# A change to a kernel

A Trainium2 kernel in raw Bass. Each change is traced through the code before it is run; then its result is given, and at the end why.

## The inputs

From the reference program:

~~~python
kernel_name = 'mk_conv_preact_d4_conv_nchw256_e988b3'
~~~

The reference program's inputs, by name, type and shape:

~~~text
x: float32 [4, 256, 64, 64]
L0_conv_conv_w: float32 [256, 256]
L0_conv_bn1_g: float32 [256]
L0_conv_bn1_b: float32 [256]
L0_conv_bn1_m: float32 [256]
L0_conv_bn1_v: float32 [256]
L0_conv_dw_w: float32 [256, 1, 3, 3]
L0_conv_dw_b: float32 [256]
L0_conv_dwbn_g: float32 [256]
L0_conv_dwbn_b: float32 [256]
L0_conv_dwbn_m: float32 [256]
L0_conv_dwbn_v: float32 [256]
L0_conv_off_w: float32 [72, 256]
L0_conv_off_b: float32 [72]
L0_conv_mask_w: float32 [36, 256]
L0_conv_mask_b: float32 [36]
L0_conv_inproj_w: float32 [256, 256]
L0_conv_inproj_b: float32 [256]
L0_conv_outproj_w: float32 [256, 256]
L0_conv_outproj_b: float32 [256]
L0_conv_bn2_g: float32 [256]
L0_conv_bn2_b: float32 [256]
L0_conv_bn2_m: float32 [256]
L0_conv_bn2_v: float32 [256]
L0_conv_se_down_w: float32 [64, 256]
L0_conv_se_down_b: float32 [64]
L0_conv_se_up_w: float32 [256, 64]
L0_conv_se_up_b: float32 [256]
L0_conv_fc1_w: float32 [1024, 256]
L0_conv_fc1_b: float32 [1024]
L0_conv_fc2_w: float32 [256, 1024]
L0_conv_fc2_b: float32 [256]
L1_conv_base_kernel: float32 [8, 32, 32, 3, 3]
L1_conv_ap_w1: float32 [64, 256]
L1_conv_ap_b1: float32 [64]
L1_conv_ap_w2: float32 [8, 64]
L1_conv_ap_b2: float32 [8]
L1_conv_meta_w1: float32 [64, 256]
L1_conv_meta_b1: float32 [64]
L1_conv_meta_w2: float32 [256, 64]
L1_conv_meta_b2: float32 [256]
L2_conv_w_qkv: float32 [1536, 256]
L2_conv_w_out: float32 [256, 512]
L2_conv_b_out: float32 [256]
L2_conv_gamma: float32 [256]
L2_conv_beta: float32 [256]
L3_conv_w_hw: float32 [64, 4, 3, 3]
L3_conv_b_hw: float32 [64]
L3_conv_s_hw: float32 []
L3_conv_w_w: float32 [64, 4, 1, 11]
L3_conv_b_w: float32 [64]
L3_conv_s_w: float32 []
L3_conv_w_h: float32 [64, 4, 11, 1]
L3_conv_b_h: float32 [64]
L3_conv_s_h: float32 []
~~~

## The kernel

This version passes the check below. Parts that the changes do not touch are left out, as marked.

~~~python
from contextlib import ExitStack
import concourse.bass as bass
from concourse import mybir
ALU = mybir.AluOpType
ACT = mybir.ActivationFunctionType
AX_X = mybir.AxisListType.X
F32 = mybir.dt.float32
F16 = mybir.dt.float16
U32 = mybir.dt.uint32
B, C, H, W = 4, 256, 64, 64
P = 128
KC = C // P
HW = H * W
CHUNK = 512
ROWS = CHUNK // W
CHUNKS = HW // CHUNK
PAIRS = CHUNKS // 2
SUBS = CHUNK // P
TILES = HW // P
G, K2 = 4, 9
GC = C // G
PTS = G * K2
CORNERS = 4
DIL = 6
FC = 4 * C // P
HEADS, DH = 8, 64
HID = HEADS * DH
KH = HID // P
CG = 32
# ... lines 30 to 37 left out
HALFP = HW // 2
# ... lines 39 to 48 left out
START = 2
OBUFS = 3
HALF = TILES // 2
# ... lines 52 to 76 left out
R_SIZE = R_ME2 + C
Q_Q, Q_K, Q_V, Q_O = 0, KC * HID, 2 * KC * HID, 3 * KC * HID
Q_SIZE = Q_O + KH * C
WA_SIZE = R_SIZE + KC * K2 * P
WB_SIZE = Q_SIZE + 3 * 1024 + 512
assert A_SIZE <= WA_SIZE and F_SIZE <= WB_SIZE
class Own:
    def __init__(self, eng, sem):
        self.eng, self.sem, self.n, self.at, self.k = eng, sem, 0, 0, 0
    def enter(self, it, per):
        self.at, self.per, self.k = it * per, per, 0
# ... lines 88 to 90 left out
        self.at, self.k = 0, 0
    def link(self, ins):
        self.k += 1
        ins.then_inc(self.sem, 1)
        self.eng.wait_ge(self.sem, self.at + (self.n + self.k))
    def settle(self):
        self.n, self.k = self.n + self.k, 0
def network_kernel(nc, x, par, wa, wr, wf, wq, w3, out):
    ctx = ExitStack()
    with ctx:
# ... lines 101 to 105 left out
        def sem(name):
            if name not in sems:
                sems[name] = ctx.enter_context(nc.semaphore(name))
            return sems[name]
# ... lines 110 to 118 left out
        wa_sb = sb("wa_sb", [P, WA_SIZE])
# ... lines 120 to 125 left out
        img1 = sb("img1", [P, KC * HW])
        img2 = sb("img2", [P, IMG2])
        cb = sb("cb", [P, 4 * 1024])
        stats = sb("stats", [P, KC * CHUNKS * 6])
        ostats = sb("ostats", [P, KC * B * CHUNKS * 6])
        sm = sb("sm", [P, 504])
        PS = ctx.enter_context(nc.psum_tensor("PS", [P, 8, 512], F32))
        wps = PS[:, 7, 0:PTS * CORNERS]
        def v(name, k=None, rows=P):
            a, w = COL[name]
            return params[0:rows, a:a + w] if k is None else params[0:rows, a + k:a + k + 1]
# ... lines 137 to 149 left out
        a_hid, m_hid, ang, sin_c, cos_c, mod = small(1), small(1), small(2), small(2), small(2), small(2)
# ... lines 151 to 164 left out
        def terms(b, half):
            if b == 0:
                n = HALF * PTS
                slots = [img1[:, TILES * 3 * PTS + j * n:TILES * 3 * PTS + (j + 1) * n] for j in range(8)]
                at = TILES * 3 * PTS + 8 * n
# ... lines 170 to 178 left out
        i2 = [img2[:, j * 1024:(j + 1) * 1024] for j in range(9)]
        def seg(t, start, n):
            return t[:, bass.ds(start, n)]
        def chunk_of(t, k, c):
            return seg(t, c * CHUNK + k * HW, CHUNK)
        def padded(k, c, dy, dx):
            return seg(img2, c * (ROWS * YPITCH) + (k * YPLANE + dy * YPITCH + dx), ROWS * YPITCH)\
                .rearrange("p (r x) -> p r x", x=YPITCH)[:, :, 0:W]
# ... lines 187 to 195 left out
        wa_end = wa_sb[:, L3_TAPS * P:].bitcast(F16)
# ... lines 197 to 201 left out
        def pair_rows(s, j, form, part, d, dx):
            pitch, top, left = PAD_FORM[form]
            return seg(pads[j][form][part], s * (PAIR_ROWS * pitch) + ((top + d) * pitch + left + dx), PAIR_ROWS * pitch)\
                .rearrange("p (r x) -> p r x", x=pitch)[:, :, 0:W]
        def interior(form, late=0):
            pitch, top, left = PAD_FORM[form]
            at = (top + late) * pitch + left
            return padf[form][:, at:at + H // 2 * pitch].rearrange("p (r x) -> p r x", x=pitch)[:, :, 0:W]
# ... lines 210 to 213 left out
        def rows(ap):
            return ap.rearrange("p (r x) -> p r x", x=W)
        def wseg(region, a, n):
            return region[:, a:a + n]
        x_img = x.rearrange("b (k p) h w -> b p k (h w)", p=P)
        out_img = out.rearrange("b (k p) h w -> b p k (h w)", p=P)
        def done(eng, name, n):
# ... lines 221 to 226 stand in the diff
        store_sems = [f"{name}{h}" for name in ("y_stored", "t_stored", "o_stored") for h in range(2)] \
            + ["d_stored", "q_stored"]
        block = ctx.enter_context(nc.Block())
        ENG = ("sp", "pe", "act", "dve")
        class Barrier:
            def __init__(self, eng, me):
                self.eng, self.me, self.n = eng, me, 0
            def __call__(self):
                self.n += 1
                if self.me == "sp":
                    self.eng.sem_inc(sem("sp_phase"), 1)
                else:
                    self.eng.drain().then_inc(sem(self.me + "_phase"), 1)
                for e in ENG:
                    if e != self.me:
                        self.eng.wait_ge(sem(e + "_phase"), self.n)
        plan = [("A", 0, None)] + [("A", b, 0) for b in range(1, B)] + [("REST", None, 0)]
        for k in range(1, B):
            plan += [("F", k - 1, k), ("L1", k - 1, k), ("L2", k - 1, k)] + [("REST", None, k)] * (k < B - 1)
# ... lines 246 to 259 stand in the diff
                self.share = len(self.left)
            def give(self, part_of=1, whole=1):
                for _ in range(min(len(self.left), -(-self.share * part_of // whole))):
                    self.unit(*self.left.pop(0))
# ... lines 264 to 266 left out
            def ended(self, part, gi, turns=PAIRS):
                self.apart = True
                if gi is not None:
                    self.taken[gi] = self.taken.get(gi, 0) + TURNS[part] * turns
# ... lines 271 to 277 left out
            def rest(self, eng, gi, after=None):
                first = self.taken.get(gi, 0)
                if first < TILES:
                    with eng.Fori(0, TILES - first) as i:
                        for g in range(G):
                            self.unit(gi, i + first, g, 0)
                        if after:
                            after(gi, i + first, 1)
                self.taken[gi] = TILES
        @block.gpsimd
        def _(pool):
            def unit(b, t, g, stage, at):
                pool.wait_ge(sem("ring_free"), t * G + (b * TILES * G + g + 1))
                pool.sem_inc(sem("unit_begun"), 1)
# ... lines 292 to 297 left out
            def quad(b, i, last):
                for stage in range(2):
                    pool.wait_ge(sem("idx_staged"), i * 2 + (b * TILES // 2 + stage + 1))
                    for h in range(2):
                        t = i * 4 + (2 * stage + h)
                        for g in range(G):
                            if h == 1 and g == G - 1 and not (last and stage == 1):
                                pool.wait_ge(sem("ring_free"), t * G + (b * TILES * G + g + 1))
                                nc.gpsimd.tensor_copy(idx_stage[:, 1 - stage, :], seg(idx[:, b % 2, :], t * PTS + PTS, 2 * PTS))\
                                    .then_inc(sem("idx_staged"), 1)
                            unit(b, t, g, stage, h * PTS)
            for b in range(B):
# ... lines 310 to 316 left out
                first = 0
                if b == 0:
                    first = HALF // 4 - 1
                    with pool.Fori(0, first) as i:
                        quad(b, i, False)
                    pool.wait_ge(sem("idx_loaded"), 16)
                with pool.Fori(0, TILES // 4 - 1 - first) as i:
                    quad(b, i + first, False)
                quad(b, TILES // 4 - 1, True)
        @block.sync
# ... lines 327 to 332 stand in the diff
            barrier = Barrier(sp, "sp")
            loads = {"wa": 0, "wb": 0}
            def store_sums(b, first, n):
                for j in range(n):
                    t = first + j
# ... lines 338 to 343 left out
            def load_weights(b, half):
                part = slice(half * HALF * PTS * CORNERS, (half + 1) * HALF * PTS * CORNERS)
                sp.dma_start(wt[:, part], w_dram[b][:, part]).then_inc(sem(f"wt_loaded{half}"), 16)
# ... lines 347 to 349 left out
            def chunks(part, gi, body, last_body=None, sums_first=False):
                def turn(i, run, streaming=True):
                    if not sums_first:
                        run(i)
                    if gi is not None and streaming:
                        store_sums(gi, i * TURNS[part] + stream.taken.get(gi, 0), TURNS[part])
                    if sums_first:
                        run(i)
                turns = PAIRS - 1 if last_body else PAIRS
                with sp.Fori(0, turns) as i:
                    turn(i, body)
                if last_body:
                    turn(turns, last_body, part != "L2b")
                stream.ended(part, gi, turns if part == "L2b" else PAIRS)
            def A(b, gi):
                if b == 0:
                    sp.dma_start(params[:], par).then_inc(sem("par_loaded"), 16)
                for k in range(KC):
                    sp.dma_start(img1[:, k * HW:(k + 1) * HW], x_img[b][:, k, :]).then_inc(sem(f"x_loaded{k}"), 16)
# ... lines 369 to 373 left out
                if b == 0:
                    sp.wait_ge(sem("zeros"), 1)
                    pieces = [(t, first, slot) for t in tab for slot in range(2) for first in (slot * HW, slot * HW + W // 2)]
                    for (t, first, slot), name in zip(pieces, store_sems + ["pads_stored"] * (len(pieces) - len(store_sems))):
# ... lines 378 to 418 left out
                sp.dma_start(idx_dram[b], img1[:, 0:TILES * PTS].bitcast(U32)).then_inc(sem("w_stored"), 16)
# ... lines 420 to 425 left out
            def F(b, gi):
# ... lines 427 to 461 left out
            def L1(b, gi):
# ... lines 463 to 521 left out
            def L3():
# ... lines 523 to 531 left out
                def store(b, q, first, n):
                    for par in range(2):
                        dst = out[b][q * SC:(q + 1) * SC].rearrange("c (r two) x -> two c r x", two=2)[par]
                        src = x3[b % 2][par * SC:(par + 1) * SC, q * HALFP + first * W:q * HALFP + (first + n) * W]
                        sp.dma_start(dst[:, first:first + n, :], rows(src)).then_inc(sem(f"out_stored{q}"), 16)
# ... lines 537 to 576 left out
        def _(pe):
            barrier = Barrier(pe, "pe")
            count = {"wa": 0, "wb": 0, "gn": 0}
            def mm(o, l, r, start, stop, **kw):
                return nc.tensor.matmul(o, l, r, start=start, stop=stop, **kw)
# ... lines 582 to 584 left out
            def group_average():
                count["gn"] += 1
                pe.wait_ge(sem("gn_moments"), count["gn"])
                mm(PS[:, 6, 0:4], v("gavg"), ms, True, True).then_inc(sem("gn_grouped"), 1)
            def loop(body):
                with pe.Fori(0, PAIRS) as i:
                    body(i)
            def A(b):
                loaded("wa")
                conv = wseg(wa_sb, A_CONV, 512)
                inp, om = wseg(wa_sb, A_INP, 512), wseg(wa_sb, A_OM, 6 * PTS)
# ... lines 596 to 599 left out
                for oc in range(KC):
                    for k in range(KC):
                        last = mm(PS[:, 6, oc:oc + 1], conv[:, k * C + oc * P:k * C + (oc + 1) * P], gn_t[:, k:k + 1],
# ... lines 603 to 605 left out
                def a1(i):
                    for h in range(2):
                        n, c = i * 2 + (b * CHUNKS + h), i * 2 + h
                        room(pe, "aZ", n)
                        for oc in range(KC):
                            for k in range(KC):
                                last = mm(PS[:, 2 * h + oc, :], conv[:, k * C + oc * P:k * C + (oc + 1) * P],
                                          chunk_of(img1, k, c), k == 0, k == KC - 1)
                        last.then_inc(sem("aC"), 1)
# ... lines 615 to 624 stand in the diff
                        last.then_inc(sem("aX"), 1)
                loop(a1)
                barrier()
                def depthwise(c, h):
                    for tap in range(K2):
                        last = mm(rows(PS[:, 2 * h, :]), wseg(wa_sb, A_DW + tap * P, P),
                                  padded(0, c, tap // 3, tap % 3), tap == 0, tap == K2 - 1)
                    last.then_inc(sem("dD"), 1)
                def a2(i, last_pair=False):
                    for h in range(2):
                        n, c = i * 2 + (b * CHUNKS + h), i * 2 + h
                        if not last_pair:
                            done(pe, "dZ", n)
                            depthwise(c + 2, h)
                        done(pe, "dT", n)
                        room(pe, "dE", n)
                        for s in range(SUBS):
                            for k in range(KC):
                                last = mm(PS[:, 4 + h, s * 3 * PTS:(s + 1) * 3 * PTS],
# ... lines 644 to 653 left out
            def F(b):
                loaded("wb")
                outp, fc1, fc2 = wseg(wb_sb, F_OUT, 512), wseg(wb_sb, F_FC1, KC * 4 * C), wseg(wb_sb, F_FC2, FC * C)
                def f1(i):
                    for h in range(2):
                        n, m = i * 2 + (b * CHUNKS + h), i + b * PAIRS
                        pe.wait_ge(sem(f"fD{h}"), m * 16 + 16)
                        room(pe, "fC", n)
                        for k in range(KC):
                            for s in range(SUBS):
                                last = nc.tensor.transpose(PS[:, 2 * h + k, s * P:(s + 1) * P],
                                                           i2[h][:, s * C + k * P:s * C + (k + 1) * P], v("ident"))
                        last.then_inc(sem("fT"), 1)
# ... lines 667 to 676 stand in the diff
                barrier()
                pe.wait_ge(sem("se_mean"), b + 1)
                for k in range(KC):
                    last = mm(PS[0:64, 7, 0:1], wseg(wb_sb, F_DOWN, KC * 64)[:, k * 64:(k + 1) * 64], xmean[:, k:k + 1],
# ... lines 681 to 683 left out
                for oc in range(KC):
                    last = mm(PS[:, 6, oc:oc + 1], wb_sb[0:64, F_UP + oc * P:F_UP + (oc + 1) * P], s_hid[0:64, 0:1], True, True)
                last.then_inc(sem("se_products"), 1)
                pe.wait_ge(sem("se_gate"), b + 1)
                for hc in range(FC):
                    for k in range(KC):
                        last = mm(PS[:, 5, hc:hc + 1], fc1[:, k * 4 * C + hc * P:k * 4 * C + (hc + 1) * P], s_gc[:, k:k + 1],
# ... lines 691 to 693 left out
                def f2(i):
                    for h in range(2):
                        n, c = i * 2 + (b * CHUNKS + h), i * 2 + h
                        def up(q):
                            room(pe, "gB", n * 4 + q)
                            for j in range(2):
                                for k in range(KC):
                                    at = k * 4 * C + (2 * q + j) * P
                                    last = mm(PS[:, 2 * (q % 2) + j, :], fc1[:, at:at + P], chunk_of(img1, k, c),
                                              k == 0, k == KC - 1)
                            last.then_inc(sem("gH"), 1)
# ... lines 705 to 716 stand in the diff
                        up(1)
                        down(0)
                        up(2)
                        down(1)
# ... lines 721 to 723 left out
                loop(f2)
                barrier()
            def L1(b):
# ... lines 727 to 729 left out
                for j, at in enumerate((R_AP1, R_ME1)):
                    for k in range(KC):
                        last = mm(PS[0:64, 6, j:j + 1], wa_sb[:, at + k * 64:at + (k + 1) * 64], pooled[:, k:k + 1],
# ... lines 733 to 735 left out
                for j, (at, hid) in enumerate(((R_AP2, a_hid), (R_ME2, m_hid))):
                    for oc in range(KC):
                        last = mm(PS[:, 5, 2 * j + oc:2 * j + oc + 1], wa_sb[0:64, at + oc * P:at + (oc + 1) * P], hid[0:64, :],
# ... lines 739 to 741 left out
                def l1(i):
                    for h in range(2):
                        n, c = i * 2 + (b * CHUNKS + h), i * 2 + h
                        room(pe, "lX", n)
                        for k in range(KC):
                            for tap in range(K2):
                                at = R_SIZE + (k * K2 + tap) * P
# ... lines 749 to 755 stand in the diff
                group_average()
                barrier()
                wq_, wk_ = wseg(wb_sb, Q_Q, KC * HID), wseg(wb_sb, Q_K, KC * HID)
                wv_, wo_ = wseg(wb_sb, Q_V, KC * HID), wseg(wb_sb, Q_O, KH * C)
                kx = wseg(wb_sb, Q_SIZE, 1024)
                kxt, bd, mt = wseg(wb_sb, Q_SIZE + 1024, 1024), wseg(wb_sb, Q_SIZE + 3072, 512), wseg(wb_sb, Q_SIZE + 2048, 1024)
                E_, QS = img2[:, 2048:4096], img2[:, 4096:6144]
                def keys(n, h, first=False):
                    pe.wait_ge(sem("cXN"), n + 1)
                    if not first:
                        pe.wait_ge(sem("cQs"), n * 2)
                    for half in range(2):
                        for m in (2 * half, 2 * half + 1):
                            for k in range(KC):
                                last = mm(PS[:, m, :], wk_[:, k * HID + m * P:k * HID + (m + 1) * P],
                                          i2[h][:, k * CHUNK:(k + 1) * CHUNK], k == 0, k == KC - 1)
                        last.then_inc(sem("cK"), 1)
                def la(i, last_pair=False):
                    for h in range(2):
                        n = i * 2 + (b * CHUNKS + h)
                        xn = i2[h]
# ... lines 777 to 779 left out
                        for s in range(SUBS):
                            for k in range(KC):
                                last = nc.tensor.transpose(PS[:, s // 2, (s % 2) * C + k * P:(s % 2) * C + (k + 1) * P],
                                                           xn[:, k * CHUNK + s * P:k * CHUNK + (s + 1) * P], v("ident"))
                        last.then_inc(sem("cX"), 1)
                        for half in range(2):
# ... lines 786 to 789 left out
                                pe.wait_ge(sem("cXT"), n + 1)
                            for s in (2 * half, 2 * half + 1):
                                for k in range(KC):
                                    last = mm(PS[:, (s + 2) % 4, :], xn[:, k * CHUNK + s * P:k * CHUNK + (s + 1) * P],
# ... lines 794 to 806 stand in the diff
                            for m in range(KH):
                                last = mm(PS[:, 4 + m // 2, (m % 2) * C:(m % 2 + 1) * C], et[:, m * P:(m + 1) * P],
                                          cb[:, s * C:(s + 1) * C],
                                          s == 0 and m % 2 == 0, s == SUBS - 1, skip_group_check=True)
# ... lines 811 to 819 left out
                        for half in range(2):
                            if not final:
                                pe.wait_ge(sem("cE"), n * 2 + (3 + half))
                            for m in (2 * half, 2 * half + 1):
                                for s in range(SUBS):
                                    last = nc.tensor.transpose(PS[:, m, s * P:(s + 1) * P],
                                                               QS[:, s * HID + m * P:s * HID + (m + 1) * P], v("ident"))
                            last.then_inc(sem("cQT"), 1)
                keys(b * CHUNKS, 0, first=True)
# ... lines 829 to 833 left out
                for k in range(KC):
                    for m in range(KH):
# ... lines 836 to 862 left out
            def L3():
                flat = PS[:].rearrange("p a n -> p (a n)")
                def average(b):
                    pe.wait_ge(sem("e_moments"), b + 1)
                    mm(PS[:, 7, 0:2 * SETS], v("gavg2"), e_ms, True, True).then_inc(sem("e_grouped"), 1)
# ... lines 868 to 898 left out
        def _(act):
            barrier = Barrier(act, "act")
            count = {"gn": 0}
            def A_(o, i, f, **kw):
                return nc.scalar.activation(o, i, f, **kw)
            def loop(func, body):
                nc.scalar.preload_act_table(func)
                with act.Fori(0, PAIRS) as i:
                    body(i)
# ... lines 908 to 911 left out
            def A(b):
# ... lines 913 to 976 left out
            def F(b):
# ... lines 978 to 1007 left out
            def L1(b):
# ... lines 1009 to 1022 left out
                for k in range(KC):
                    last = A_(img2[:, k * YPLANE:(k + 1) * YPLANE].rearrange("p (r x) -> p r x", x=YPITCH)[:, 1:H + 1, 1:W + 1],
                              rows(img1[:, k * HW:(k + 1) * HW]), ACT.Identity, bias=gn_t[:, k:k + 1], scale=gn_s[:, k:k + 1])
                barrier()
                barrier()
            def L2(b):
                deviation()
                barrier()
                E_, QS, QC = img2[:, 2048:4096], img2[:, 4096:6144], img2[:, 6144:8192]
                def normalised(c, h):
                    for k in range(KC):
                        last = A_(i2[h][:, k * CHUNK:(k + 1) * CHUNK], chunk_of(img1, k, c), ACT.Identity,
                                  bias=gn_t[:, k:k + 1], scale=gn_s[:, k:k + 1])
                    last.then_inc(sem("cXN"), 1)
                def exponentials(n):
                    act.wait_ge(sem("cS"), n + 1)
                    for half in range(2):
                        act.wait_ge(sem("cM"), n * 2 + (1 + half))
                        A_(kalpha[:, 2 * half:2 * half + 2], kdif[:, 2 * half:2 * half + 2], ACT.Exp)
                        for m in (2 * half, 2 * half + 1):
                            last = A_(E_[:, m * CHUNK:(m + 1) * CHUNK], PS[:, m, :], ACT.Exp, bias=kneg[:, m:m + 1],
                                      accum_out=esum[:, m:m + 1])
                        last.then_inc(sem("cE"), 1)
                def la(i, last_pair=False):
                    for h in range(2):
                        n, c = i * 2 + (b * CHUNKS + h), i * 2 + h
# ... lines 1049 to 1057 stand in the diff
                        if not last_pair:
                            normalised(c + 2, h)
                        if not (last_pair and h == 1):
                            exponentials(n + 1)
                        act.wait_ge(sem("q_stored"), n * 16 + 16)
                        for half in range(2):
                            act.wait_ge(sem("cQT"), n * 2 + (2 + half))
                            A_(QC[:, half * 1024:(half + 1) * 1024], PS[:, 2 * half:2 * half + 2, :].rearrange("p m n -> p (m n)"),
                               ACT.Copy).then_inc(sem("cQC"), 1)
# ... lines 1067 to 1076 left out
                A_(kxt, PS[:, 0:2, :].rearrange("p m n -> p (m n)"), ACT.Copy).then_inc(sem("kxt_ready"), 1)
                act.wait_ge(sem("ctx_products"), b * 3 + 3)
                A_(mt, PS[:, 3:5, :].rearrange("p m n -> p (m n)"), ACT.Copy)
                barrier()
                def lb(i):
                    for h in range(2):
                        n, m_, c = i * 2 + (b * CHUNKS + h), i + b * PAIRS, i * 2 + h
                        done(act, "bP", n)
# ... lines 1085 to 1093 left out
            def L3():
# ... lines 1095 to 1097 left out
                def scaled(b):
                    for q in range(SETS):
                        m = b * SETS + q
                        act.wait_ge(sem(f"e_o{m % OBUFS}"), 16 * (m // OBUFS + 1))
                        at = q % 2 * KC + q // 2
                        A_(obuf[m % OBUFS], obuf[m % OBUFS], ACT.Identity, bias=obn4[:, SETS + at:SETS + at + 1], scale=obn4[:, at:at + 1])\
                            .then_inc(sem("eB"), 1)
                def normalised(b):
# ... lines 1106 to 1108 left out
                    for form in range(3):
# ... lines 1110 to 1119 left out
                        A_(pads[b % 2][form][0], padf[form], ACT.Copy).then_inc(sem("eP"), 1)
# ... lines 1121 to 1137 left out
        def _(dve):
# ... lines 1139 to 1146 left out
            def unit(b, t, g, j):
                if g == 0:
                    if stream.apart:
                        vec.tensor_copy(wps, seg(wt, t * (PTS * CORNERS), PTS * CORNERS)).then_inc(sem("wt_moved"), 1)
                        dve.wait_ge(sem("wt_moved"), t + (b * TILES + 1))
                    else:
                        dve.sem_inc(sem("wt_moved"), 1)
# ... lines 1154 to 1171 left out
            def chunks(part, gi, per, body, last_body=None, sums_first=False):
                if gi is not None:
                    weights_for(gi, part != "F1")
                turns = PAIRS - 1 if last_body else PAIRS
                own.settle()
                with dve.Fori(0, turns) as i:
                    own.enter(i, per)
                    stream.begin(part, gi, i)
                    if sums_first:
                        stream.finish()
                    body(i)
                    stream.finish()
                own.leave(turns)
                if last_body:
                    stream.begin(part, None if part == "L2b" else gi, turns)
                    last_body(turns)
                    stream.finish()
                stream.ended(part, gi, turns if part == "L2b" else PAIRS)
# ... lines 1190 to 1247 left out
            def A(b, gi):
# ... lines 1249 to 1255 left out
                moments_from(stats)
# ... lines 1257 to 1260 left out
                for k in range(KC):
                    w_ = wa_sb[:, A_CONV + k * C:A_CONV + (k + 1) * C]
# ... lines 1263 to 1265 left out
                def a1(i):
                    for h in range(2):
                        n = i * 2 + (b * CHUNKS + h)
                        stream.give(1, 4)
                        done(dve, "aZ", n)
                        leaky(ych[h], ych[h]).then_inc(sem("aY"), 1)
                    for h in range(2):
                        n, m = i * 2 + (b * CHUNKS + h), i + b * PAIRS
# ... lines 1274 to 1280 stand in the diff
                barrier()
                OM = img1[:, 0:TILES * 3 * PTS]
                def depthwise(i, streaming=True):
                    for tap in range(K2):
                        w_ = v("dw_taps", tap)
                        for h in range(2):
                            acc, src = rows(dwacc[h]), padded(1, i * 2 + h, tap // 3, tap % 3)
                            if tap == 0:
# ... lines 1289 to 1291 left out
                        if tap < K2 - 1:
                            link(last)
                        if streaming and tap % 4 == 3:
                            stream.give(1, 16)
                    last.then_inc(sem("dW"), 1)
                def a2(i, last_pair=False):
                    for h in range(2):
                        n = i * 2 + (b * CHUNKS + h)
                        done(dve, "dZ", n)
# ... lines 1301 to 1304 left out
                    for h in range(2):
                        n, c = i * 2 + (b * CHUNKS + h), i * 2 + h
                        done(dve, "dO", n)
                        vec.tensor_tensor(seg(OM, c * (SUBS * 3 * PTS), SUBS * 3 * PTS).rearrange("p (s c) -> p s c", s=SUBS),
# ... lines 1309 to 1312 left out
                def index(half):
# ... lines 1314 to 1320 left out
                    part = slice(t0 * PTS, (t0 + n) * PTS)
# ... lines 1322 to 1350 left out
                    if b == 0:
                        if half == 1:
                            dve.wait_ge(sem("idx_made"), 2)
                            dve.sem_inc(sem("idx_loaded"), 16)
# ... lines 1355 to 1372 left out
                if b == 0:
# ... lines 1374 to 1387 left out
                    for j in range(2):
                        dve.sem_inc(sem(f"wt_loaded{j}"), 16)
                    barrier()
                    return
                chunks("A2", gi, K2 - 1, a2, lambda i: a2(i, True))
# ... lines 1393 to 1395 left out
            def F(b, gi):
                loaded("wb")
                def f1(i):
                    for h in range(2):
                        n, m, c = i * 2 + (b * CHUNKS + h), i + b * PAIRS, i * 2 + h
                        if h == 0:
                            stream.give(1, 2)
# ... lines 1403 to 1409 stand in the diff
                        last.then_inc(sem("fR"), 1)
                        stream.give(1, 4)
                chunks("F1", gi, 0, f1, sums_first=b == B - 1)
                if b == B - 1:
# ... lines 1414 to 1432 left out
                for k in range(KC):
                    w_ = wb_sb[:, F_FC1 + k * 4 * C:F_FC1 + (k + 1) * 4 * C]
# ... lines 1435 to 1437 left out
                def f2(i):
                    for h in range(2):
                        n, m, c = i * 2 + (b * CHUNKS + h), i + b * PAIRS, i * 2 + h
                        for q in range(4):
                            done(dve, "gZ", n * 4 + q)
                            room(dve, "gD", n * 4 + q)
                            for j in range(2):
                                half = slice(j * CHUNK, (j + 1) * CHUNK)
                                last = vec.scalar_tensor_tensor(out=i2[6 + q % 2][:, half], in0=PS[:, 2 * (q % 2) + j, :],
                                                                scalar=fb[:, 2 * q + j:2 * q + j + 1],
                                                                in1=i2[4 + q % 2][:, half], op0=ALU.add, op1=ALU.max)
                            last.then_inc(sem("gB"), 1)
                            stream.give(1, 8)
# ... lines 1451 to 1457 stand in the diff
                        dve.wait_ge(sem(f"gXl{h}"), m * 16 + 16)
                        for oc in range(KC):
                            last = vec.tensor_tensor(chunk_of(img1, oc, c), i2[8][:, oc * CHUNK:(oc + 1) * CHUNK],
                                                     i2[2 + h][:, oc * CHUNK:(oc + 1) * CHUNK], ALU.add)
                        last.then_inc(sem("gX"), 1)
                        done(dve, "gX", n)
                        for k in range(KC):
                            vec.bn_stats(seg(stats, c * 6 + k * 48, 6), chunk_of(img1, k, c))
                chunks("F2", gi, 2, f2)
                barrier()
            def L1(b, gi):
                clear_borders()
                moments_from(stats)
# ... lines 1471 to 1483 left out
                link(vec.tensor_scalar(mod, mz, 1.0, None, ALU.add))
                link(vec.reciprocal(mod, mod))
# ... lines 1486 to 1512 left out
                acc = cb[:, KC * K2 * K2:KC * K2 * (K2 + CG)].rearrange("p (k t o) -> p k t o", k=KC, t=K2)
                prod = cb[:, KC * K2 * (K2 + CG):KC * K2 * (K2 + 2 * CG)].rearrange("p (k t o) -> p k t o", k=KC, t=K2)
                base = wseg(wa_sb, R_BASE, KC * K2 * CG).rearrange("p (k t o) -> p k t o", k=KC, t=K2)
                lt4 = lt.rearrange("p (k t o) -> p k t o", k=KC, t=K2)
                for n in range(K2):
                    dst = acc if n == 0 else prod
                    for k in range(KC):
                        last = vec.tensor_tensor(dst[:, k], base[:, k, n, :].unsqueeze(1).to_broadcast([P, K2, CG]),
                                                 cf[:, n, k * K2:(k + 1) * K2].unsqueeze(2).to_broadcast([P, K2, CG]), ALU.mult)
# ... lines 1522 to 1524 left out
                for q in range(P // CG):
                    r_ = slice(q * CG, (q + 1) * CG)
# ... lines 1527 to 1529 left out
                def l1(i):
                    for h in range(2):
                        n, c = i * 2 + (b * CHUNKS + h), i * 2 + h
                        stream.give(1, 4)
                        done(dve, "lC", n)
                        for k in range(KC):
                            last = vec.scalar_tensor_tensor(out=chunk_of(img1, k, c), in0=PS[:, 2 * h + k, :], scalar=mod[:, k:k + 1],
                                                            in1=chunk_of(img1, k, c), op0=ALU.mult, op1=ALU.add)
                        last.then_inc(sem("lX"), 1)
                        done(dve, "lX", n)
# ... lines 1540 to 1546 stand in the diff
                bd = wseg(wb_sb, Q_SIZE + 3072, 512)
                loaded("wb")
                vec.memset(kmax, -3.0e38)
                vec.memset(ksum, 0.0)
                vec.memset(kx, 0.0)
                vec.memset(bd, 0.0)
                moments_from(stats)
                barrier()
                QS = img2[:, 4096:6144]
                def maximum(n):
                    for half in range(2):
                        s2 = slice(2 * half, 2 * half + 2)
# ... lines 1559 to 1566 left out
                def la(i, last_pair=False):
                    for h in range(2):
# ... lines 1569 to 1582 left out
                        for s in range(SUBS):
                            part = slice(s * HEADS, (s + 1) * HEADS)
# ... lines 1585 to 1628 left out
            def quantise():
                loaded("wa")
                at = 0
# ... lines 1632 to 1639 left out
            def L3():
# ... lines 1641 to 1688 left out
                def finish(b, half, form):
                    for i in range(2):
                        k = b * 12 + half * 6 + form * 2 + i
                        dve.wait_ge(sem("eC"), k + 1)
                        at = (form + 1) * HALFP + (half * 2 + i) * CHUNK
# ... lines 1694 to 1730 left out
def _lay_out(i):
# ... lines 1732 to 1768 left out
    tap = np.arange(K2)
# ... lines 1770 to 1822 left out
~~~

## The check

Each version is built for the chip and then run in the instruction-level simulator with its race detector on. The run must end, and the outputs must be finite and agree with the reference within bounds. A version can fail by a data race, a semaphore race, a deadlock, NaN or inf, wrong values, a read of memory that it has not written, or a refusal by the build. The simulator fills memory that was never written with NaN and refuses most reads of bytes that still belong to an earlier tile.

## Change 1, to the kernel above

~~~diff
--- before.py
+++ after.py
@@ -221,6 +221,14 @@
             eng.wait_ge(sem(name), n + (START + 1))
         def room(eng, name, n):
             eng.wait_ge(sem(name), n + 1)
+        def packed(n):
+            return START + (B - 1) * CHUNKS + n
+        def turned_half(b, s, half):
+            return PS[:, 6 + (s % 2 if b == B - 1 else 0), half * 256:(half + 1) * 256]
+        def half_turned(n, s, half):
+            return n * 8 + s * 2 + half + 1
+        def half_copied(n, s, half):
+            return n * 8 + s * 2 + half + 5
         two_deep = ["aZ", "aY", "aC", "aP", "aX", "aXE", "dZ", "dT", "dD", "dO", "dE",
                     "fT", "fC", "fO", "fR", "gH", "gZ", "gB", "gD", "gX", "lC", "lX",
                     "cKs", "cET", "cQC", "bP", "bO", "bS"]
@@ -246,14 +254,20 @@
         plan += [("F", B - 1, B - 1), ("L1", B - 1, None), ("L2", B - 1, None), ("L3", None, None)]
         TURNS = {"A1": 1, "A2": 1, "F1": 1, "F2": 2, "L1": 2, "L2a": 2, "L2b": 1,
                  "L1 last": 1}
-        APART = ("A2", "L1", "L1 last", "L2b")
+        APART = ("A1", "A2", "F1", "F2", "L1", "L1 last", "L2a", "L2b")
+        def deep(phase, b):
+            return b == (0 if phase == "A" else B - 1)
+        def pair(phase, b, h):
+            return 6 if h and deep(phase, b) else 4
+        def emptied(eng, name, phase, b, n):
+            eng.wait_ge(sem(name), n + (1 if deep(phase, b) else START))
         class Stream:
             def __init__(self, unit, turned=None):
                 self.unit, self.turned, self.taken, self.left = unit, turned, {}, []
                 self.apart = True
             def begin(self, part, gi, i):
                 self.left = []
-                self.apart = part in APART
+                self.apart = part in APART and not (part == "F1" and gi == B - 1)
                 if gi is not None:
                     n = TURNS[part]
                     self.left = [(gi, i * n + (self.taken.get(gi, 0) + j), g, j) for j in range(n) for g in range(G)]
@@ -327,6 +341,7 @@
         def _(sp):
             for name in two_deep:
                 sp.sem_inc(sem(name), START)
+            sp.sem_inc(sem("cET"), START)
             for name in ("cS", "cQT"):
                 sp.sem_inc(sem(name), 1)
             sp.sem_inc(sem("ring_free"), G)
@@ -615,10 +630,10 @@
                     for h in range(2):
                         n = i * 2 + (b * CHUNKS + h)
                         done(pe, "aY", n)
-                        room(pe, "aXE", n)
+                        emptied(pe, "aXE", "A", b, n)
                         for s in range(SUBS):
                             for k in range(KC):
-                                last = mm(PS[:, 4 + 2 * h + s // 2, (s % 2) * C:(s % 2 + 1) * C],
+                                last = mm(PS[:, pair("A", b, h) + s // 2, (s % 2) * C:(s % 2 + 1) * C],
                                           ych[h][:, k * CHUNK:(k + 1) * CHUNK].rearrange("p (x s) -> p s x", s=SUBS)[:, s, :],
                                           inp[:, k * C:(k + 1) * C],
                                           k == 0, k == KC - 1)
@@ -667,10 +682,10 @@
                     for h in range(2):
                         n = i * 2 + (b * CHUNKS + h)
                         done(pe, "fC", n)
-                        room(pe, "fR", n)
+                        emptied(pe, "fR", "F", b, n)
                         for oc in range(KC):
                             for k in range(KC):
-                                last = mm(PS[:, 4 + 2 * h + oc, :], outp[:, k * C + oc * P:k * C + (oc + 1) * P],
+                                last = mm(PS[:, pair("F", b, h) + oc, :], outp[:, k * C + oc * P:k * C + (oc + 1) * P],
                                           i2[4 + h][:, k * CHUNK:(k + 1) * CHUNK], k == 0, k == KC - 1)
                         last.then_inc(sem("fO"), 1)
                 loop(f1)
@@ -705,12 +720,12 @@
                         def down(q):
                             done(pe, "gB", n * 4 + q)
                             if q == 0:
-                                room(pe, "gX", n)
+                                emptied(pe, "gX", "F", b, n)
                             hb = i2[6 + q % 2]
                             for j in range(2):
                                 for oc in range(KC):
                                     at = (2 * q + j) * C + oc * P
-                                    last = mm(PS[:, 4 + 2 * h + oc, :], fc2[:, at:at + P], hb[:, j * CHUNK:(j + 1) * CHUNK],
+                                    last = mm(PS[:, pair("F", b, h) + oc, :], fc2[:, at:at + P], hb[:, j * CHUNK:(j + 1) * CHUNK],
                                               q == 0 and j == 0, q == 3 and j == 1)
                             last.then_inc(sem("gD"), 1)
                         up(0)
@@ -749,7 +764,25 @@
                                 last = mm(PS[:, 2 * h + k, :].rearrange("p (r x) -> p r x", x=W), wseg(wa_sb, at, P),
                                           padded(k, c, tap // 3, tap % 3), tap == 0, tap == K2 - 1)
                         last.then_inc(sem("lC"), 1)
-                loop(l1)
+                def l1_packed(quad, k):
+                    if quad:
+                        pe.wait_ge(sem("lX"), packed(k + 1))
+                    for tap in range(K2):
+                        for j in range(4):
+                            for r in range(4):
+                                to = (r + j) % 4
+                                at = R_SIZE + (k * K2 + tap) * P + r * CG
+                                rs, os_ = slice(r * CG, (r + 1) * CG), slice(to * CG, (to + 1) * CG)
+                                last = mm(rows(PS[os_, 2 * j + k, :]), wa_sb[rs, at:at + CG],
+                                          padded(k, quad * 4 + j, tap // 3, tap % 3)[rs], tap == 0, tap == K2 - 1,
+                                          tile_position=(r * CG, to * CG), skip_group_check=True)
+                    last.then_inc(sem("lC"), 1)
+                if b < B - 1:
+                    loop(l1)
+                else:
+                    for quad in range(2):
+                        for k in range(KC):
+                            l1_packed(quad, k)
                 barrier()
             def L2(b):
                 loaded("wb")
@@ -794,13 +827,18 @@
                                               wq_[:, k * HID:(k + 1) * HID], k == 0, k == KC - 1)
                             last.then_inc(sem("cQ"), 1)
                         def turn_(s):
-                            pe.wait_ge(sem("cET"), n * 4 + (s + 1))
-                            for m in range(KH):
-                                last = nc.tensor.transpose(PS[:, 6 + s % 2, m * P:(m + 1) * P],
-                                                           E_[:, m * CHUNK + s * P:m * CHUNK + (s + 1) * P], v("ident"))
-                            last.then_inc(sem("cTT"), 1)
+                            for half in range(2):
+                                if b == B - 1:
+                                    pe.wait_ge(sem("cET"), half_copied(n, s - 2, half))
+                                else:
+                                    pe.wait_ge(sem("cET"), half_copied(n, s - 1, half))
+                                for j in range(2):
+                                    m = 2 * half + j
+                                    last = nc.tensor.transpose(turned_half(b, s, half)[:, j * P:(j + 1) * P],
+                                                               E_[:, m * CHUNK + s * P:m * CHUNK + (s + 1) * P], v("ident"))
+                                last.then_inc(sem("cTT"), 1)
                         def product(s):
-                            done(pe, "cET", n * 4 + s)
+                            pe.wait_ge(sem("cET"), half_copied(n, s, 1))
                             if s == 0:
                                 pe.wait_ge(sem("cS"), n + 1)
                             et = i2[8][:, (s % 2) * 512:(s % 2 + 1) * 512]
@@ -1049,9 +1087,11 @@
                         act.wait_ge(sem("cX"), n + 1)
                         A_(cb[:, 0:SUBS * C], PS[:, 0:2, :].rearrange("p a n -> p (a n)"), ACT.Copy).then_inc(sem("cXT"), 1)
                         for s in range(SUBS):
-                            act.wait_ge(sem("cTT"), n * 4 + (s + 1))
                             room(act, "cKs", n * 4 + s)
-                            A_(i2[8][:, (s % 2) * 512:(s % 2 + 1) * 512], PS[:, 6 + s % 2, :], ACT.Copy).then_inc(sem("cET"), 1)
+                            for half in range(2):
+                                act.wait_ge(sem("cTT"), half_turned(n, s, half))
+                                at = (s % 2) * 512 + half * 256
+                                A_(i2[8][:, at:at + 256], turned_half(b, s, half), ACT.Copy).then_inc(sem("cET"), 1)
                             if s < 2:
                                 act.wait_ge(sem("cQs"), n * 2 + (1 + s))
                                 A_(QS[:, s * 1024:(s + 1) * 1024], QS[:, s * 1024:(s + 1) * 1024], ACT.Exp).then_inc(sem("cQe"), 1)
@@ -1274,7 +1314,7 @@
                         done(dve, "aX", n)
                         dve.wait_ge(sem(f"t_stored{h}"), m * (16 * TAB_STORES) + 16)
                         vec.tensor_tensor(xpt[h].rearrange("p (s c) -> p s c", s=SUBS),
-                                          PS[:, 4 + 2 * h:6 + 2 * h, :].rearrange("p a (s c) -> p (a s) c", s=2),
+                                          PS[:, pair("A", b, h):pair("A", b, h) + 2, :].rearrange("p a (s c) -> p (a s) c", s=2),
                                           v("inproj_row").unsqueeze(1).to_broadcast([P, SUBS, C]), ALU.add)\
                             .then_inc(sem("aXE"), 1)
                 chunks("A1", gi, 0, a1)
@@ -1403,7 +1443,7 @@
                         done(dve, "fO", n)
                         dve.wait_ge(sem(f"fY{h}"), m * 16 + 16)
                         for oc in range(KC):
-                            last = vec.scalar_tensor_tensor(out=chunk_of(img1, oc, c), in0=PS[:, 4 + 2 * h + oc, :],
+                            last = vec.scalar_tensor_tensor(out=chunk_of(img1, oc, c), in0=PS[:, pair("F", b, h) + oc, :],
                                                             scalar=v("outproj_b", oc),
                                                             in1=i2[2 + h][:, oc * CHUNK:(oc + 1) * CHUNK],
                                                             op0=ALU.add, op1=ALU.add)
@@ -1451,7 +1491,7 @@
                         done(dve, "gD", n * 4 + 3)
                         dve.wait_ge(sem(f"gYl{h}"), m * 16 + 16)
                         for oc in range(KC):
-                            last = vec.scalar_tensor_tensor(out=i2[8][:, oc * CHUNK:(oc + 1) * CHUNK], in0=PS[:, 4 + 2 * h + oc, :],
+                            last = vec.scalar_tensor_tensor(out=i2[8][:, oc * CHUNK:(oc + 1) * CHUNK], in0=PS[:, pair("F", b, h) + oc, :],
                                                             scalar=v("fc2_b", oc), in1=i2[h][:, oc * CHUNK:(oc + 1) * CHUNK],
                                                             op0=ALU.add, op1=ALU.add)
                         link(last)
@@ -1540,7 +1580,27 @@
                         for k in range(KC):
                             vec.bn_stats(seg(stats, c * 6 + k * 48, 6), chunk_of(img1, k, c))
                         stream.give(1, 4)
-                chunks("L1" if gi != B - 1 else "L1 last", gi, 0, l1)
+                def l1_packed(quad, k):
+                    n = quad * KC + k
+                    dve.wait_ge(sem("lC"), packed(n + 1))
+                    for j in range(4):
+                        img = chunk_of(img1, k, quad * 4 + j)
+                        width = (P, CG, 2 * CG, CG)[j]
+                        for first in range(0, P, width):
+                            to = slice(first, first + width)
+                            at = (first + j * CG) % P
+                            last = vec.scalar_tensor_tensor(out=img[to], in0=PS[at:at + width, 2 * j + k, :],
+                                                            scalar=mod[to, k:k + 1], in1=img[to], op0=ALU.mult, op1=ALU.add)
+                    last.then_inc(sem("lX"), 1)
+                    dve.wait_ge(sem("lX"), packed(n + 1))
+                    for j in range(4):
+                        vec.bn_stats(seg(stats, (quad * 4 + j) * 6 + k * 48, 6), chunk_of(img1, k, quad * 4 + j))
+                if b < B - 1:
+                    chunks("L1" if gi != B - 1 else "L1 last", gi, 0, l1)
+                else:
+                    for quad in range(2):
+                        for k in range(KC):
+                            l1_packed(quad, k)
                 barrier()
             def L2(b, gi):
                 kx = wseg(wb_sb, Q_SIZE, 1024)
~~~

### Trace

1. The hunks in order.
 - Helpers `packed`, `turned_half`, `half_turned` and `half_copied` are added, for lC/lX, bank 6 or 6/7, cTT and cET.
 - `APART` gains A1, F1, F2 and L2a. `deep`, `pair` and `emptied` are added. `begin` excludes F1 with gi == 3.
 - sp gives cET a second START.
 - PE a1, f1 and f2 move h=1 from banks 6,7 to 4,5 unless deep. Their waits on aXE, fR and gX go through `emptied`.
 - PE L1 at b=3 uses 32x32 tiles over all eight banks.
 - PE `turn_` and ACT la split each transposed s into halves of 256 columns.
 - DVE a1, f1 and f2 read through `pair`. DVE L1 at b=3 gains `l1_packed`.

2. `emptied` against the single pair. aXE starts at 2. For b=1, n=8 the wait is `n + START` = 10, so 8 copies are done, that is chunks 0..7. For n=9 it is 11, so chunk 8 has been read from banks 4,5 before chunk 9 overwrites them. The last, n=31, waits for 33, so chunk 30 is out. Deep b=0, n=1 waits for 2, which START meets, and it writes 6,7; n=2 waits for 3, so chunk 0 is out of 4,5. The same sums hold for fR and gX, deep at b=3; there n=24 writes bank 4, last used by n=23 on the far side of barriers.

3. Does `emptied` deadlock? DVE produces aXE(n) from aX(n) and t_stored, fR(n) from fO(n) and fY, and gX(n) from gD(4n+3) and gXl. The printed waits name no later PE chunk. Nothing printed forms a cycle.

4. Weights in `wps` = `PS[:, 7, 0:144]` while streaming. Streaming turns have gi set: A1 with b=1..3, F1/F2 with b=0..2, L2a with b=0..2. None is deep, so pair stays in 4,5. a1 uses 0..3 and 4,5; f2's `up` uses 0..3; L2a now uses bank 6 for turns. Bank 7 belongs to DVE alone there. At b=3 of F, gi is None and no unit copies weights. The wait `wt_moved >= t + (b * TILES + 1)` stands in the copying branch alone, but either branch increments by one, so mixing parts keeps the count.

5. Packed L1 count. lC and lX start at 2 and gain 8 in each of b=0..2, hence 26. `packed(n + 1)` for n=0 is 27 and for n=3 is 30. PE quad 1, k=0 waits for lX 27, which DVE (0,0) gives; k=1 waits for 28. The banks are k, 2+k, 4+k, 6+k, so DVE reading the k=0 banks does not meet PE writing the k=1 banks.

6. Packed L1 indices. Weight block r is rows 32r..32r+31 and columns `at = ... + r * CG`, the diagonal block. Output goes to quadrant (r+j)%4. DVE with j=1, first=96 reads at=(96+32)%128=0, which is r=3 to quadrant 0: right. With j=2, width 64, first=0 reads 64..127 and first=64 reads 0..63: right. With j=3, first=32 reads 0, and r=1 to (1+3)%4=0: right. Each bank and quadrant holds one accumulation group, started at tap 0 and ended at tap 8. Different row tiles do share a bank, but in different quadrants; the Trainium skill's PSUM page reports the measured collision for row tiles in one bank and quadrant. It also quotes the vendor forbidding different row tiles one bank, so a small doubt remains. The DVE op has one SBUF tensor input and one in PSUM, so the two-SBUF quadrant hazard does not arise.

7. Are banks 4..7 free at the first packed matmul? PS 6 and 5 held angle and gate products, and the results of the angle products feed the filters this conv reads. The exact wait is in lines left out; the data chain suggests order.

8. cET counts. Both START increments give 4. A copy of (n,s,half) brings it to 4 + 8n+2s+half+1, which is `half_copied`. `product(s)` waits for half 1 of s, so both halves are in. `turn_(0)` at n=0, b=0, half 0 waits for 3, half 1 for 4: free. s=1, half 0 waits for 5: half 0 of s=0 copied. The last, n=23, s=3, half 1 waits for 184+6-2+1+5=194, which is half_copied(23,2,1): 194. At b=3, s=0, n=24 the wait is 193+half, with 196 present. cTT: `n * 8 + s * 2 + half + 1`, from zero, matches two increments per s.

9. Does the shallower ring hang? ACT's copy of s=2 needs cKs at 4n+3, so product(0). PE's turn_(3) at b<3 needs that copy. The order of turns and products is left out; with the usual turn(s+1) before product(s), it proceeds. E_ is overwritten by `exponentials(n + 1)` only after ACT has waited for cTT of s=3, half 1.

10. What orders PE and ACT inside bank 6? Take b=0, n=0, s=0. PE waits for cET >= 3, transposes m=0,1 into columns 0..255 of bank 6 and increments cTT to 1. It then waits for cET >= 4, already met, and transposes m=2,3 into columns 256..511 of the same bank. ACT, released by `act.wait_ge(sem("cTT"), half_turned(n, s, half))` = 1, reads columns 0..255 of bank 6. No wait holds PE's second half until that read ends: its next wait concerns half 1 of s-1 only. The bytes are disjoint, but bank and all four quadrants are the same.

11. The pattern recurs. For s=1, half 0 needs cET 5; PE then writes columns 0..255 while ACT may be reading 256..511 of s=0. At b=3 the bank alternates between 6 and 7, yet half 1 of s is written while half 0 of the same s is read: n=24, s=0, half 1 waits for 194, and 196 is already there. The removed code put each s in a whole bank `6 + s % 2`, read only after all four transposes, so PE was in the other bank. The Trainium skill's PSUM page says a TensorE write and a ScalarE read in one bank and quadrant collide even at disjoint columns, with wrong data and an error, and that guarding must be by bank and quadrant.

12. Weighing. Counts, quadrant rotation and the weight slot hold. The unordered PE write and ACT read of bank 6 occur in the first L2 chunk and every later one. If the detector compares banks, it reports a PSUM bank conflict there; if it compares only bytes, the halves are disjoint and the version would go through. The forecast is a bank conflict.

Verdict before the run: it fails with a data race (chance of passing: 40 in 100).

### Result

The version failed with a data race.

~~~text
PsumBankConflict: PSUM bank conflict (core 0): Activation READ(PS) and the earlier PE WRITE(PS) both use PSUM bank 6, partitions 0-31, and nothing orders them: the earlier instruction is PE instruction #1502 and engine Activation is only synchronized with PE instructions through #1500.
Prior Instruction I-8526 :  PE Matmult out=[dt.float32@PS_set+3456:[[4096, 128], [1, 128]]] in=[dt.float32@params_set+424:[[1204, 128], [1, 128]], dt.float32@img2_set+3584:[[9216, 128], [1, 128]]] start_tensor_calc=True stop_tensor_calc=True is_transpose=True tile_size=(128, 128) tile_position=(0, 0)  update:S[cTT]++1
Current Instruction I-16386 : ACT Activation wait:S[cTT]>=R[Activation_tmp_16383] out=[dt.float32@img2_set+8192:[[9216, 128], [1, 256]]] in=[dt.float32@PS_set+3072:[[4096, 128], [1, 256]], 0, 1, 0] func=ActivationFunctionType.Copy  update:S[cET]++1
~~~

## Trying a fix

Steps 10 and 11 found this: PE #1502, the `[:, 512:640]` transpose of `img2`, is in bank 6's second half; the copy at `PS_set+3072` is synchronized only through #1500. Both engines must hand over whole banks; half-by-half handover would additionally make PE wait inside `turn_`.

~~~diff
--- before.py
+++ after.py
@@ -830,7 +830,7 @@
                             for half in range(2):
                                 if b == B - 1:
-                                    pe.wait_ge(sem("cET"), half_copied(n, s - 2, half))
+                                    pe.wait_ge(sem("cET"), half_copied(n, s - 2, 1))
                                 else:
-                                    pe.wait_ge(sem("cET"), half_copied(n, s - 1, half))
+                                    pe.wait_ge(sem("cET"), half_copied(n, s - 1, 1))
                                 for j in range(2):
                                     m = 2 * half + j
@@ -1090,5 +1090,5 @@
                             room(act, "cKs", n * 4 + s)
                             for half in range(2):
-                                act.wait_ge(sem("cTT"), half_turned(n, s, half))
+                                act.wait_ge(sem("cTT"), half_turned(n, s, 1))
                                 at = (s % 2) * 512 + half * 256
                                 A_(i2[8][:, at:at + 256], turned_half(b, s, half), ACT.Copy).then_inc(sem("cET"), 1)
~~~

ACT now reads after both halves are turned, and PE writes after both halves of the bank's previous `s` are copied. The first wait, 4, is met by the two STARTs; at n=24, s=0 it is 194 against 196. In `turn_` PE needs no copy of the current `s`, so no new cycle is visible. The left-out order of turns and products, and packed L1 behind this fault, remain the risk. Chance of passing: 77 in 100.

The patched version passed the check.

The run confirms that whole-bank hand-over orders the accesses; the patched version was not run on a chip. The patch cures the fault and gives up only the overlap of turning one half with copying the other. The cause's "`[:, 512:640]` transpose" is false: the transpose reads `img2` columns 3584 to 3711. Its "must hand over whole banks" is too strong, since its own half-by-half alternative also gives order.

## Why change 1 failed

The deciding rule is on the Trainium skill's PSUM page: two engines may not be in one bank and quadrant unordered, and a TensorE write against a ScalarE read was measured as an error with wrong data even at disjoint columns. A chip can be harmed too, where the write and the read overlap in time (not run). Before the change, one `cTT` increment per `s` released a whole bank, and the next `s` went to the other bank.

The trace in hindsight. Step 10 decided it; step 11 extends it correctly.

Step 4 is false in "At b=3 of F, gi is None": the plan holds `("F", B - 1, B - 1)`, so gi is 3. Its "None is deep" falls with it, since F1 at b=3 has gi set and is deep. F1 is kept out of `wps` by `not (part == "F1" and gi == B - 1)`; what F2 does there rests on lines left out.

Step 2 is false in "last used by n=23": in `plan`, L2 at b=2 comes between that chunk and F at b=3, and its `product` writes banks 4 and 5. The counts of step 2 do not depend on it.

Steps 7 and 9 rested on left-out lines, and step 9 guessed the order of turns and products. Step 12's doubt is settled: between two engines in PSUM the detector compares bank and quadrant, and disjoint bytes do not help. The patched version keeps the packed L1 and `pair` edits, which supports the counts of step 2 and steps 5 and 6 in the simulator, though no run tested those hunks alone.

To carry over. When a PSUM hand-over between two of TensorE, ScalarE and VectorE is split finer than a bank and quadrant, check that waits order every access of one engine there against every access of the other, reads included and even where the columns are disjoint. Either side may be the one that waits: in the patch the read of the first half waits for the write of the second.
